# A change to a kernel

A Trainium2 kernel in raw Bass. Each change is traced through the code before it is run; then its result is given, and at the end why.

## The inputs

From the reference program:

~~~python
kernel_name = 'mk_vit_tower_d1_tok_img512_r4_83a207'
~~~

The reference program's inputs, by name, type and shape:

~~~text
x: float32 [64, 3, 112, 112]
L0_tok_W_patch: float32 [768, 128]
L0_tok_b_patch: float32 [128]
L0_tok_pos_embed: float32 [1, 49, 128]
L0_tok_W_coord: float32 [128, 8]
L0_tok_b_coord: float32 [8]
L0_tok_W_spinor: float32 [128, 4]
L0_tok_b_spinor: float32 [4]
L0_tok_W_embed: float32 [8, 128]
L0_tok_b_embed: float32 [128]
L0_tok_ln_gamma: float32 [128]
L0_tok_ln_beta: float32 [128]
L0_tok_W_out: float32 [128, 128]
L0_tok_b_out: float32 [128]
L0_attn_Lambda_re: float32 [128, 64]
L0_attn_Lambda_im: float32 [128, 64]
L0_attn_P: float32 [128, 64, 2]
L0_attn_B: float32 [128, 64, 2]
L0_attn_C: float32 [128, 64, 2]
L0_attn_D: float32 [128]
L0_attn_log_step: float32 [128]
L0_ffn_gate_w: float32 [8, 128]
L0_ffn_gate_b: float32 [8]
L0_ffn_sw1: float32 [2, 512, 128]
L0_ffn_sb1: float32 [2, 512]
L0_ffn_sw2: float32 [2, 128, 512]
L0_ffn_sb2: float32 [2, 128]
L0_ffn_rw1: float32 [8, 512, 128]
L0_ffn_rb1: float32 [8, 512]
L0_ffn_rw2: float32 [8, 128, 512]
L0_ffn_rb2: float32 [8, 128]
~~~

## The kernel

This version passes the check below. Parts that the changes do not touch are left out, as marked.

~~~python
from contextlib import ExitStack
import concourse.bass as bass
from concourse import mybir
F32 = mybir.dt.float32
F32R = mybir.dt.float32r
F16 = mybir.dt.float16
BF16 = mybir.dt.bfloat16
I32 = mybir.dt.int32
U32 = mybir.dt.uint32
ALU = mybir.AluOpType
ACT = mybir.ActivationFunctionType
AX = mybir.AxisListType
# ... lines 13 to 15 left out
D = 128
# ... lines 17 to 20 left out
NS, E = 2, 8
NX = NS + E
T = B * L
PAIR = 2 * L
NPAIR = B // 2
GP = 4
GT = GP * PAIR
NG = T // GT
TILES = 4
TI = B // TILES
TR = TI * NH
HR = TR // 2
KT = C * 2
HP = D // 2
CH = HP // TILES
CONV_H = 16
CONVS = D // CONV_H
HB = 4
HALF = HB // 2
W_OUT = 3
W_CONV = 12
W_END = 17
LN_EPS = 1e-5
KIND = 8
BLK = 256
NQ = (2 * T + E * 127) // 128
NDBL = 24
NB = NDBL + NQ - 2 * NDBL
SLOTS = NQ * 128
TILES_OF = BLK // 128
NSH = NG * NS
RW = FO + F + FO * D + D
NJ = NPAIR * 2
JG = 16
NCNT = (T + BLK - 1) // BLK
# ... lines 56 to 68 stand in the diff
S_TURN = 3
V_BPATCH, V_GAMMA, V_BETA, V_RB2 = 0, 1, 2, 3
V_SB2 = V_RB2 + E
V_B1 = V_SB2 + NS
NV = V_B1 + NX * FO
LOW = 32
def tiles_of(i):
    return TILES_OF if i < NDBL else 1
def first_of(i):
    return TILES_OF * i - max(0, i - NDBL)
def moved(i, n):
    return 16 * sum(tiles_of(k) for k in range(i % n, i + 1, n))
def tower(nc, x, W_patch, b_patch, pos_embed, W_coord, b_coord, W_spinor, b_spinor, W_embed, b_embed,
          ln_gamma, ln_beta, W_out, b_out, Lambda_re, Lambda_im, P_, B_, C_, D_, log_step,
          gate_w, gate_b, sw1, sb1, sw2, sb2, rw1, rb1, rw2, rb2, c_ident, c_tan, c_dft, out):
    ctx = ExitStack()
    with ctx:
        base = (nc.sbuf_base + 31) // 32 * 32
        end = {}
        def place(name, shape, region, dt=F32):
            size = 2 if dt in (F16, BF16) else 4
            for n in shape[1:]:
                size *= n
            at = end[region]
            end[region] = (at + size + 31) // 32 * 32
            return nc.alloc_sbuf_tensor_at(name, shape, dt, offset=at)
        def region(name, start, size):
            end[name] = start
            return start + size
        def sem(name):
            return ctx.enter_context(nc.semaphore(name))
        at = base
        SA, SB_, SC, SH = 2 * NX * F * 8, PAIR * D * 4, 2 * NX * F * 4, NPAIR * D * 4
        region("w", at, SA); at = region("a", at, SA)
        region("y", at, SB_); region("b1", at, 0); at = region("b", at, SB_)
        region("su", at, SC); region("cv", at, 0); region("st", at, SC); at = region("g", at, SC)
        base_h = at
        at = region("h", at, SH)
        region("x", at, SH); at = region("u", at, SH)
        region("k", at, 0)
# ... lines 109 to 127 left out
        lsraw = place("lsraw", [HP, 2], "su")
        lsrep = place("lsrep", [HP, 2, N], "su")
        kk = place("kk", [L, D, KIND], "a")
        kf = place("kf", [128, CH // 4 * L], "a")
        zeros = place("zeros", [L, D], "su")
        Wp = place("Wp", [128, KT, D], "a")
        wout = place("wout", [D, D], "a")
        wce = place("wce", [D, D], "a")
        assert end["a"] <= base + SA, (end["a"] - base, SA)
        ws1 = place("ws1", [D, NS, 2, F], "w", F32R)
        tab = place("tab", [128, E, RW], "w")
        ws2 = place("ws2", [128, NS, FO * D], "w")
        wb = [place(f"wb{i}", [128, RW], "w") for i in range(WB)]
        rbb = place("rbb", [128, E, D], "w")
        colf = place("colf", [PAIR, 128], "w")
        pidf = place("pidf", [128, 1], "w")
        steps = place("steps", [PAIR, 2, NCNT], "w")
        starts = place("starts", [1, NB], "w")
        anew = place("anew", [PAIR, 2, E], "w")
        idf = place("idf", [PAIR, NPAIR], "w")
        dump = place("dump", [128, NQ], "w")
        allone = place("allone", [PAIR, PAIR], "w", BF16)
        keep = place("keep", [PAIR, E, NPAIR + 1], "w")
        rowof = place("rowof", [PAIR, 128, JG], "w", F16)
        assert end["w"] <= base + SA, (end["w"] - base, SA)
# ... lines 153 to 162 stand in the diff
        tops = place("tops", [PAIR, 2, NPAIR], "y")
        red = place("red", [PAIR, NPAIR], "y")
        cwk = place("cwk", [PAIR, 2, NPAIR], "y")
        sel = place("sel", [PAIR, E, NPAIR], "y", BF16)
        cum = place("cum", [PAIR, E, NPAIR + 1], "y", BF16)
        run = place("run", [PAIR, E, NPAIR + 1], "y")
        ranks = place("ranks", [PAIR, E, NPAIR], "y")
        low = place("low", [PAIR, PAIR], "y", BF16)
        cnt = place("cnt", [PAIR, E], "y")
        blocks = place("blocks", [PAIR, 2, E], "y")
        bupto = place("bupto", [PAIR, 2, E], "y")
        shiftby = place("shiftby", [PAIR, E], "y")
        ends2 = place("ends2", [PAIR, E], "y")
        limit = place("limit", [PAIR, E], "y")
        singles = place("singles", [PAIR, 1], "y")
        onward = place("onward", [PAIR, E], "y")
        over = place("over", [PAIR, E, NPAIR], "y")
        ownlast = place("ownlast", [1, NB], "y")
        ownsum = place("ownsum", [1, NB], "y")
        ownint = place("ownint", [1, NB], "y", I32)
        pos = place("pos", [PAIR, 2, NPAIR], "y")
        posi = place("posi", [PAIR, NJ], "y", I32)
        posq = place("posq", [PAIR, NJ], "y", I32)
        qh = place("qh", [PAIR, NJ], "y", F16)
        rh = place("rh", [PAIR, NJ], "y", F16)
        idh = place("idh", [PAIR, NPAIR], "y", F16)
        inv = place("inv", [128, 2, NQ], "y")
        who = place("who", [128, NQ], "y")
        flag = place("flag", [128, NQ], "y")
# ... lines 192 to 202 stand in the diff
        ymx = [place(f"ymx{i}", [PAIR, GP, D], "x") for i in range(4)]
        assert end["x"] <= end["u"] + SH, (end["x"], end["u"])
        Vr = place("Vr", [128, HP, KIND], "b1")
        Vq = place("Vq", [128, HP, KIND], "b1")
        VR = place("VR", [128, CH, 2 * KIND], "b1")
        VQ = place("VQ", [128, CH, 2 * KIND], "b1")
        bT = place("bT", [128, CH, L], "b1")
        dT = place("dT", [128, CH, L], "b1")
        end["kt"] = end["b1"]
        kt = place("kt", [L, 12, D], "kt")
        RT = place("RT", [128, CH, L], "b1")
        QT = place("QT", [128, CH, L], "b1")
        prod = place("prod", [128, 14, HP], "su")
        par = place("par", [128, 8, HP], "b1")
        skip = place("skip", [L, D], "b1")
        assert end["b1"] <= end["b"] - SB_ // 2, (end["b1"], end["b"])
        raw1 = place("raw1", [128, NX * FO, D], "st")
        raw2 = place("raw2", [D, NX, F], "st")
        cv = [place(f"cv{i}", [128, 4 * PAIR], "cv") for i in range(2)]
        gf = [place(f"gf{i}", [128, FO, GT], "g") for i in range(2)]
        Bm = [place(f"Bm{i}", [PAIR, 128, JG], "g", F16) for i in range(2)]
        Am = [place(f"Am{i}", [PAIR, NQ, JG], "g", F16) for i in range(2)]
        Av = [place(f"Av{i}", [PAIR, NQ, JG], "g", F16) for i in range(2)]
        ym = [place(f"ymg{i}", [PAIR, GP, D], "g") for i in range(4)]
        ym = [(ym if c % 2 == 0 else ymx)[c // 2] for c in range(NG)]
# ... lines 228 to 239 stand in the diff
        bsp = place("bsp", [PAIR, DS], "k")
        gbb = place("gbb", [PAIR, E], "k")
        gwT = place("gwT", [D, E], "k")
        vcol = place("vcol", [D, NV], "k")
        posb = place("posb", [D, L], "k")
        sb2s = place("sb2s", [D, 1], "k")
        tan2 = place("tan2", [128, L], "k")
        tcol = place("tcol", [L, 1], "k")
        dft = place("dft", [L, 2 * L], "k")
        s2 = place("s2", [128, HP], "k")
        a1 = place("a1", [128, HP], "k")
        a2 = place("a2", [128, HP], "k")
        eps = place("eps", [PAIR, 2 * GP], "k")
        mhalf = place("mhalf", [PAIR, 2 * GP], "k")
        mv = [place(f"mv{i}", [PAIR, 2 * GP, 2], "k") for i in range(2)]
        st = [place(f"st{i}", [PAIR, 2 * GP, 6], "k") for i in range(2)]
        rstd = [place(f"rstd{i}", [PAIR, 2 * GP], "k") for i in range(2)]
        shift = place("shift", [PAIR, 2 * GP], "k")
        sp = place("sp", [PAIR, 2 * GP, DS], "k")
        k0 = place("k0", [PAIR, 2 * GP], "k")
        none = place("none", [PAIR, 2 * GP], "k")
        ones = place("ones", [LOW + 1, PAIR], "k", F32R)
        bhl = place("bhl", [LOW + 1, 2, D], "k", F32R)
        ksb = place("ksb", [L, D], "k")
        rev = place("rev", [PAIR, E], "k")
        assert end["k"] <= nc.sbuf_usable_end, (end["k"], nc.sbuf_usable_end)
        kpad = nc.dram_tensor("kpad", [HB, 2 * L, D // HB], F32).ap()
        yd = nc.dram_tensor("yd", [T, D], F32).ap()
        rd = nc.dram_tensor("rd", [2 * T + SLOTS, D], F32).ap()
        bank = [ctx.enter_context(nc.psum_tensor(f"bank{i}", [128, 512], F32)) for i in range(8)]
        ld_par, ld_tok, ld_vec, ld_wp = sem("ld_par"), sem("ld_tok"), sem("ld_vec"), sem("ld_wp")
        ld_x = [sem(f"ld_x{c}") for c in range(C)]
        ld_raw, ld_skip, ld_zero, ld_zero0 = sem("ld_raw"), sem("ld_skip"), sem("ld_zero"), sem("ld_zero0")
        ld_rbb = sem("ld_rbb")
        ld_toep = [sem(f"ld_toep{i}") for i in range(HB)]
        ld_w = [sem(f"ld_w{i}") for i in range(WB)]
# ... lines 276 to 282 stand in the diff
        zero_ready, coef_ready, pool_const = sem("zero_ready"), sem("coef_ready"), sem("pool_const")
        bias_ready = sem("bias_ready")
        b_ready, sq_ready, rec_ready, q_ready = (sem(n) for n in ("b_ready", "sq_ready", "rec_ready", "q_ready"))
        cauchy_done, kf_ready, kf_T, kk_ready, at_ready, k_T, k_ready = (sem(n) for n in (
            "cauchy_done", "kf_ready", "kf_T", "kk_ready", "at_ready", "k_T", "k_ready"))
        tp_done = [sem(f"tp_done{i}") for i in range(2)]
        tp_copied = [sem(f"tp_copied{i}") for i in range(2)]
        x_sorted = [sem(f"x_sorted{c}") for c in range(C)]
        proj_done, xT_ready, a_done, mani_read, xtok_ready, xtok_used, xn_ready = (
            [sem(f"{n}{i}") for i in range(2)] for n in
            ("proj_done", "xT_ready", "a_done", "mani_read", "xtok_ready", "xtok_used", "xn_ready"))
        xnT_done, xnT_ready, wout_done, h_ready, u_ready = (
            [sem(f"{n}{i}") for i in range(2)] for n in
            ("xnT_done", "xnT_ready", "wout_done", "h_ready", "u_ready"))
        stats_ready, rstd_ready = ([sem(f"{n}{i}") for i in range(2)] for n in ("stats_ready", "rstd_ready"))
        w_T, w_hi, w_lo, biases_in = sem("w_T"), sem("w_hi"), sem("w_lo"), sem("biases_in")
        conv_done, conv_copied, conv_T, conv_read = sem("conv_done"), sem("conv_copied"), sem("conv_T"), sem("conv_read")
        stats2, rstd2, y_T, y_in, yh_ready, yl_ready = (sem(n) for n in ("stats2", "rstd2", "y_T", "y_in", "yh_ready", "yl_ready"))
        y_ready = [sem(f"y_ready{i}") for i in range(2)]
        gate_done, lg_ready, exp_ready, sel_ready, rank_T, rank_read = (sem(n) for n in (
            "gate_done", "lg_ready", "exp_ready", "sel_ready", "rank_T", "rank_read"))
        sort_const, sort_tables, own_ready, hot_ready, inv_T, idx_ready = (sem(n) for n in (
            "sort_const", "sort_tables", "own_ready", "hot_ready", "inv_T", "idx_ready"))
        up_done, act_done, split_done, down_done = sem("up_done"), sem("act_done"), sem("split_done"), sem("down_done")
        acc_ready, sum_T, h_added = sem("acc_ready"), sem("sum_T"), sem("h_added")
        tin_done, x_ready, og_ready = (sem(n) for n in ("tin_done", "x_ready", "og_ready"))
        scl_ready, out_ready = sem("scl_ready"), sem("out_ready")
        block = ctx.enter_context(nc.Block())
        def weights(i):
            if i < NS:
                return ws1[:, i, 0, :]
            if i < NX:
                return tab[:, i - NS, FO:FO + F]
            if i < NX + NS:
                return ws2[:, i - NX, :]
            return tab[:, i - NX - NS, FO + F:FO + F + FO * D]
        def shared_at(q):
            return 0 <= q < NU and ORDER[q] < NSH
        def routed_at(q):
            return 0 <= q < NU and ORDER[q] >= NSH
        def width(q):
            return GT if ORDER[q] < NSH else 128 * tiles_of(ORDER[q] - NSH)
        def bias1(n, o):
            if n < NSH:
                at = V_B1 + FO * (n % NS) + o
                return vcol[:, at:at + 1]
            return wb[(n - NSH) % WB][:, o:o + 1]
# ... lines 330 to 337 left out
        def cauchy_b(engine, ops, k):
            ops.tensor_tensor(bT[:, :, :], over_l(s2, k), tan2[:, :].unsqueeze(1).broadcast_to([128, CH, L]), ALU.mult)
# ... lines 340 to 348 left out
        def _(sp_):
            def load_x(k, c):
                src = x[bass.ds(TI * k, TI), c].rearrange("b (p i) w -> b p (i w)", p=NH)
                sp_.dma_start(Xc[c][:, :], src).then_inc(ld_x[c], 16)
            def load(dst, src, s):
                sp_.dma_start(dst, src).then_inc(s, 16)
# ... lines 355 to 371 left out
            sp_.wait_ge(zero_ready, 1)
            sp_.dma_start(kpad[:, L:2 * L, :].rearrange("b l d -> l b d"),
                          zeros[:, :].rearrange("l (b d) -> l b d", b=HB)).then_inc(st_zero, 16)
            sp_.dma_start(skip[L - 1:L, :], D_.unsqueeze(0)).then_inc(ld_skip, 16)
            with sp_.Fori(1, TILES) as k:
                for c in range(C):
                    sp_.wait_ge(x_sorted[c], k)
                    load_x(k, c)
            sp_.wait_ge(bias_ready, 1)
            sp_.wait_ge(st_zero, 16)
            for dst, src in ((raw1[:, 0:NS * FO, :], sw1), (raw1[:, NS * FO:NX * FO, :], rw1)):
                sp_.dma_start(dst, src.rearrange("e (o p) d -> p (e o) d", p=128)).then_inc(ld_raw, 16)
            for dst, src in ((raw2[:, 0:NS, :], sw2), (raw2[:, NS:NX, :], rw2)):
                sp_.dma_start(dst, src.rearrange("e d f -> d e f")).then_inc(ld_raw, 16)
            sp_.wait_ge(st_zero, 16)
            def zero_block(b, lo, hi, s):
                src = kpad[lo:hi, L:2 * L, :].rearrange("b l h -> b (l h)").unsqueeze(0).broadcast_to([L, hi - lo, L * D // HB])
                dst = Tt[b * L:(b + 1) * L, lo:hi, b * L:(b + 1) * L, :].rearrange("m b l h -> m b (l h)")
                sp_.dma_start(dst, src).then_inc(s, 16)
            def toeplitz(block):
                for b in range(2):
                    src = bass.AP(kpad.tensor, block * 2 * L * (D // HB), [[D // HB, L], [1, L * D // HB]])
                    dst = Tt[b * L:(b + 1) * L, block, (1 - b) * L:(2 - b) * L, :].rearrange("m l h -> m (l h)")
                    sp_.dma_start(dst, src).then_inc(ld_toep[block], 16)
            zero_block(0, HALF, HB, ld_zero)
            sp_.wait_ge(cauchy_done, TILES)
            zero_block(1, 0, HB, ld_zero)
            sp_.wait_ge(k_ready, 1)
            sp_.dma_start(kpad[:, 0:L, :].rearrange("b l d -> l b d"), ksb[:, :].rearrange("l (b d) -> l b d", b=HB)).then_inc(st_k, 16)
            sp_.wait_ge(st_k, 16)
            for block in range(HALF, HB):
                toeplitz(block)
            zero_block(0, 0, HALF, ld_zero0)
            for block in range(HALF):
                toeplitz(block)
            for half in range(2):
                sp_.wait_ge(proj_done[half], TILES)
            sp_.dma_start(rbb[:, :, :], rb2.unsqueeze(0).broadcast_to([128, E, D])).then_inc(ld_rbb, 16)
            def store_y(c):
                sp_.wait_ge(y_ready[c % 2], c // 2 + 1)
                dst_ = yd.rearrange("(i p) d -> i p d", p=NPAIR)[:, GP * c:GP * (c + 1), :]
                sp_.dma_start(dst_, ym[c][:, :, :]).then_inc(st_y, 16)
            def load_weights(i):
                e = sp_.value_load(ownint[0:1, i:i + 1], min_val=0, max_val=E - 1)
                if i >= WB:
                    sp_.wait_ge(og_ready, i - WB + 1)
                sp_.dma_start(wb[i % WB][:, :], tab[:, bass.ds(e, 1), :].rearrange("p e f -> p (e f)")).then_inc(ld_w[i % WB], 16)
            def load_routed(c):
                if c == 0:
                    for i in range(2):
                        sp_.wait_ge(scattered[i], moved(NB - 2 + i, 2))
                if c >= RKS:
                    sp_.wait_ge(out_ready, c - RKS + 1)
                part = rd[0:2 * T, :].rearrange("(i p k) d -> i p k d", p=NPAIR, k=2)[:, GP * c:GP * (c + 1), :, :]
                sp_.dma_start(rk[c % RKS][:, :, :, :], part).then_inc(ld_r[c % RKS], 16)
# ... lines 427 to 433 stand in the diff
            sp_.wait_ge(w_hi, 2 * NX)
            sp_.wait_ge(biases_in, 1)
            for i in range(NB):
                load_weights(i)
            for c in range(RKS):
                load_routed(c)
            for c in range(NG):
# ... lines 441 to 448 stand in the diff
                pool.dma_start(dst, src).then_inc(ld_vec, 16)
            load(prow[:, :], pos_embed[0])
            for at, src in ((V_BPATCH, rows(b_patch)), (V_GAMMA, rows(ln_gamma)), (V_BETA, rows(ln_beta)), (V_RB2, rb2),
                            (V_SB2, sb2), (V_B1, sb1.rearrange("e (o p) -> (e o) p", p=128)),
                            (V_B1 + NS * FO, rb1.rearrange("e (o p) -> (e o) p", p=128))):
                load(vrows[at:at + src.shape[0], :], src)
            load(wcrow[:, :], W_coord)
            load(gwrow[:, :], gate_w)
            load(we[:, :], W_embed)
            load(bccol[:, :], b_coord.unsqueeze(1))
            nc.gpsimd.memset(skip[:, :], 0.0)
            nc.gpsimd.memset(zeros[:, :], 0.0).then_inc(zero_ready, 1)
            nc.gpsimd.memset(VR[:, :, :], 0.0)
            nc.gpsimd.memset(VQ[:, :, :], 0.0)
            for e in range(E):
                nc.gpsimd.memset(rev[:, e:e + 1], float(E - e))
            nc.gpsimd.memset(none[:, :], 0.0)
            nc.gpsimd.memset(eps[:, :], LN_EPS)
            nc.gpsimd.memset(mhalf[:, :], -0.5).then_inc(pool_const, 1)
            pool.wait_ge(pool_const, 1)
            def inv_std(i, n):
                nc.gpsimd.tensor_tensor(rstd[i][:, 0:n], mv[i][:, 0:n, 1], eps[:, 0:n], ALU.add)
                pool.drain()
                return nc.gpsimd.tensor_tensor(rstd[i][:, 0:n], rstd[i][:, 0:n], mhalf[:, 0:n], ALU.pow)
            def shifts(i, n):
                pool.drain()
                nc.gpsimd.tensor_tensor(shift[:, 0:n], mv[i][:, 0:n, 0], rstd[i][:, 0:n], ALU.mult)
                pool.drain()
                return nc.gpsimd.tensor_tensor(shift[:, 0:n], none[:, 0:n], shift[:, 0:n], ALU.subtract)
            for k in range(TILES + 1):
                if k < TILES:
# ... lines 480 to 489 left out
                    nc.gpsimd.tensor_tensor(RT[:, :, :], dT[:, :, :], over_l(a1, k), ALU.mult)
                    nc.gpsimd.tensor_tensor(QT[:, :, :], dT[:, :, :], bT[:, :, :], ALU.mult).then_inc(q_ready, 1)
# ... lines 492 to 516 left out
            for c in range(NG // 2):
                pool.wait_ge(stats2, 2 * (c + 1))
                cols = slice(2 * GP * c, 2 * GP * (c + 1))
                G.tensor_tensor(rs2[:, cols], mv2[:, cols, 1], eps[:, :], ALU.add)
# ... lines 521 to 523 left out
                G.tensor_tensor(sf2[:, cols], mv2[:, cols, 0], rs2[:, cols], ALU.mult)
# ... lines 525 to 540 left out
            pool.wait_ge(st_y, 16 * NG)
# ... lines 542 to 548 left out
        def _(act):
# ... lines 550 to 645 left out
                               bank[3 + 4 * (i % 2)][:, 0:4 * PAIR].rearrange("p (s t) -> p s t", s=4)[:, :, ::-1]).then_inc(conv_copied, 1)
                high_weights(conv_weights(i), conv_weights(i + 1))
            def norm(c):
                act.wait_ge(rstd2, c // 2 + 1)
                for g in range(GP):
                    p = GP * c + g
                    last = nc.scalar.activation(ym[c][:, g, :], h[:, p, :], ACT.Identity, scale=rs2[:, p:p + 1], bias=sf2[:, p:p + 1])
                last.then_inc(y_ready[c % 2], 1)
            def keep_y(c):
                act.wait_ge(y_T, c + 1)
                nc.scalar.copy(y32(c), bank[5 + (c + 1) % 2][:, 0:GT]).then_inc(y_in, 1)
            def high_y(c):
                act.wait_ge(y_in, c + 1)
                nc.scalar.copy(yh[:, tokens(c)], y32(c)).then_inc(yh_ready, 1)
            def gelu(q):
                n = ORDER[q]
                for o in range(FO):
                    act.wait_ge(up_done, FO * q + o + 1)
                    if o == 0 and q >= 2:
                        act.wait_ge(down_done, q - 1)
                    nc.scalar.activation(gf[q % 2][:, o, 0:width(q)], bank[o][:, 0:width(q)], ACT.Gelu, bias=bias1(n, o)).then_inc(act_done, 1)
            def total(c):
                act.wait_ge(down_done, AT[NS * c + NS - 1] + 1)
                if c >= 1:
                    act.wait_ge(sum_T, c)
# ... lines 671 to 677 stand in the diff
                    last = nc.scalar.mul(scl[c % 2][:, g, :], rk[c % RKS][:, g, 0, :], cwk[:, 0, p:p + 1])
                last.then_inc(scl_ready, 1)
            high_weights(W_END, 2 * NX)
            norm(0)
            norm(2)
            keep_y(0)
            keep_y(1)
            norm(4)
            keep_y(2)
            keep_y(3)
            norm(6)
            for c in range(4, NG):
                keep_y(c)
            high_y(0)
            high_y(1)
            gelu(0)
            for q in range(NU):
                if shared_at(q - 1) and ORDER[q - 1] % NS == NS - 1:
                    total(ORDER[q - 1] // NS)
                if q == S_EXP:
                    act.wait_ge(lg_ready, 1)
                    nc.scalar.activation(pr[:, :, :], lg[:, :, :], ACT.Exp)
                    nc.scalar.activation(cwk[:, :, :], tops[:, :, :], ACT.Exp).then_inc(exp_ready, 1)
                if q + 1 < NU:
                    gelu(q + 1)
# ... lines 703 to 709 stand in the diff
            V = nc.vector
            dve.wait_ge(ld_par, 16 * 8)
            V.tensor_copy(lsrep[:, :, :], lsraw[:, :].unsqueeze(2).broadcast_to([HP, 2, N])).then_inc(lsrep_ready, 1)
            dve.wait_ge(par_T, 1)
            V.tensor_copy(par[:, :, :].rearrange("p a b -> p (a b)"), bank[7][:, :])
            dve.drain()
            Pr, Pi, Br, Bi, Cr, Ci, Lr, Li = (par[:, i, :] for i in range(8))
            V.tensor_scalar(a1[:, :], Lr, -1.0, 1e-4, ALU.mult, ALU.max)
            dve.drain()
            V.tensor_tensor(a2[:, :], a1[:, :], a1[:, :], ALU.mult)
            def cauchy_r(k):
                dve.wait_ge(sq_ready, k + 1)
                V.tensor_tensor(dT[:, :, :], dT[:, :, :], over_l(a2, k), ALU.add)
                dve.drain()
                V.reciprocal(dT[:, :, :], dT[:, :, :]).then_inc(rec_ready, 1)
            def token_stats(i, at, src):
                for g in range(GP):
                    V.bn_stats(st[i][:, at + g, :], src(g))
                dve.drain()
                for g in range(GP):
                    last = V.bn_aggr(mv[i][:, at + g, :], st[i][:, at + g, :])
                return last
            def evacuate_x(k, half, first):
                dve.wait_ge(proj_done[half], k + 1)
                if not first:
                    dve.wait_ge(a_done[half], k)
                V.tensor_tensor(xT[half][:, :].rearrange("p (b h w) -> p b h w", b=HR // NH, h=NH),
                                bank[2 + half][:, 0:GT].rearrange("p (w b h) -> p b h w", w=NH, h=NH),
                                posb[:, :].rearrange("p (h w) -> p h w", h=NH).unsqueeze(1).broadcast_to([D, HR // NH, NH, NH]),
                                ALU.add).then_inc(xT_ready[half], 1)
            def spinors(k):
                dve.wait_ge(a_done[1], k + 1)
                V.tensor_tensor(sp[:, :, :], bank[7][0:PAIR, GT:GT + 2 * GP * DS].rearrange("p (g s) -> p g s", s=DS),
                                bsp[:, :].unsqueeze(1).broadcast_to([PAIR, 2 * GP, DS]), ALU.add)
                dve.drain()
                V.tensor_tensor(sp[:, :, :], sp[:, :, :], sp[:, :, :], ALU.mult)
                dve.drain()
                V.tensor_reduce(k0[:, :], sp[:, :, :], AX.X, ALU.add)
                dve.drain()
            def enhance(k, half):
                dve.wait_ge(xtok_ready[half], k + 1)
                for g in range(GP):
                    last = V.scalar_tensor_tensor(xe[half][:, g, :], bank[4 + half][0:PAIR, g * D:(g + 1) * D],
                                                  k0[:, GP * half + g:GP * half + g + 1], xtok[half][:, g, :], ALU.mult, ALU.add)
# ... lines 754 to 758 left out
            def first_norm(k):
                dve.wait_ge(rstd_ready[0], k + 1)
                for half in range(2):
                    for g in range(GP):
                        n = GP * half + g
                        last = V.tensor_scalar(xe[half][:, g, :], xe[half][:, g, :], mv[0][:, n, 0:1], rstd[0][:, n:n + 1],
                                               ALU.subtract, ALU.mult)
# ... lines 766 to 775 left out
            def root_products():
                dve.wait_ge(kk_ready, TILES)
                tt(0, r01, r10, ALU.mult); tt(1, i01, i10, ALU.mult); tt(2, r01, i10, ALU.mult); tt(3, i01, r10, ALU.mult)
                V.tensor_scalar(t[4], r11, 1.0, None, ALU.add); tt(5, i11, i11, ALU.mult)
                dve.drain()
                tt(6, t[0], t[1], ALU.subtract); tt(7, t[2], t[3], ALU.add); tt(8, t[4], t[4], ALU.mult)
                dve.drain()
            def at_roots():
                tt(8, t[8], t[5], ALU.add); tt(0, t[6], t[4], ALU.mult); tt(1, t[7], i11, ALU.mult)
                tt(2, t[7], t[4], ALU.mult); tt(3, t[6], i11, ALU.mult)
                dve.drain()
                V.reciprocal(t[8], t[8]); tt(0, t[0], t[1], ALU.add); tt(2, t[2], t[3], ALU.subtract)
                dve.drain()
                tt(0, t[0], t[8], ALU.mult); tt(2, t[2], t[8], ALU.mult)
# ... lines 790 to 792 left out
                V.tensor_scalar(t[1], t[2], tcol[:, 0:1], None, ALU.mult); V.tensor_scalar(t[3], t[0], tcol[:, 0:1], None, ALU.mult)
                dve.drain()
                tt(10, t[0], t[1], ALU.subtract)
                V.tensor_tensor(t[11], t[2], t[3], ALU.add).then_inc(at_ready, 1)
# ... lines 797 to 800 left out
            def expert_biases():
                V.tensor_copy(tab[:, :, 0:FO], vcol[:, V_B1 + FO * NS:V_B1 + FO * NX].rearrange("p (e o) -> p e o", o=FO))
# ... lines 803 to 828 left out
            for i, (p, q) in enumerate(products):
                V.tensor_tensor(prod[:, i, :], p, q, ALU.mult)
            V.memset(Vr[:, :, KIND - 1], 0.0)
            dve.drain()
            for i in range(7):
                V.tensor_tensor(Vr[:, :, i], prod[:, 2 * i, :], prod[:, 2 * i + 1, :], ALU.subtract if i in (1, 3, 5) else ALU.add)
# ... lines 835 to 837 left out
            V.tensor_scalar(Vq[:, :, 1:KIND:2], Vr[:, :, 0:KIND:2], -1.0, None, ALU.mult).then_inc(coef_ready, 1)
# ... lines 839 to 844 left out
            V.tensor_scalar(posb[:, :], bank[5][:, 64:64 + L], vcol[:, V_BPATCH:V_BPATCH + 1], None, ALU.add)
            V.tensor_tensor(sb2s[:, :], vcol[:, V_SB2:V_SB2 + 1], vcol[:, V_SB2 + 1:V_SB2 + 2], ALU.add)
# ... lines 847 to 852 left out
            for at in (0, LOW):
                row = slice(at, at + 1)
                V.memset(ones[row, :].bitcast(F32), 1.0)
                V.tensor_tensor(brow[row, 0, :], brow[row, 0, :], bank[6][row, D:2 * D], ALU.add)
# ... lines 857 to 871 left out
            low_weights(1, NS)
            dve.wait_ge(rstd_ready[1], TILES)
            for g in range(GP):
                n = GP + g
                p = 2 * GP * (TILES - 1) + n
                last = V.tensor_scalar(u[:, p, :], h[:, p, :], mv[1][:, n, 0:1], rstd[1][:, n:n + 1], ALU.subtract, ALU.mult)
            last.then_inc(u_ready[1], 1)
            expert_biases()
            for i in range(CONVS):
                dve.wait_ge(conv_T, i + 1)
                part = h[:, :, conv_channel(i):conv_channel(i) + CONV_H]
                V.tensor_tensor(part, part, bank[4 + i % 3][0:PAIR, :].rearrange("p (c g) -> p g c", c=CONV_H),
                                ALU.add).then_inc(conv_read, 1)
# ... lines 885 to 897 left out
            def norm(c):
                dve.wait_ge(rstd2, c // 2 + 1)
                for g in range(GP):
                    p = GP * c + g
                    last = V.tensor_scalar(ym[c][:, g, :], h[:, p, :], mv2[:, p, 0:1], rs2[:, p:p + 1], ALU.subtract, ALU.mult)
                last.then_inc(y_ready[c % 2], 1)
            def add_shared(c):
                dve.wait_ge(sum_T, c + 1)
                part = h[:, GP * c:GP * (c + 1), :]
                V.tensor_tensor(part, part, bank[5][0:PAIR, :].rearrange("p (g d) -> p g d", g=GP), ALU.add).then_inc(h_added, 1)
            def wide(v):
                return v.unsqueeze(2).broadcast_to([PAIR, NPAIR, E])
            def pick(k, values):
# ... lines 911 to 914 left out
                V.tensor_tensor(tie[:, :, :], eq[:, :, :], rev[:, :].unsqueeze(1).broadcast_to([PAIR, NPAIR, E]), ALU.mult)
# ... lines 916 to 920 left out
            def choose():
                dve.wait_ge(gate_done, NG)
                V.tensor_tensor(lg[:, :, :], bank[7][0:PAIR, 0:NPAIR * E].rearrange("p (g e) -> p g e", e=E),
                                gbb[:, :].unsqueeze(1).broadcast_to([PAIR, NPAIR, E]), ALU.add)
                dve.drain()
                pick(0, lg)
                V.scalar_tensor_tensor(pr[:, :, :], hots[:, 0, :, :], -3e38, lg[:, :, :], ALU.mult, ALU.add)
# ... lines 928 to 931 left out
                V.tensor_tensor(sel[:, :, :], one, two, ALU.add)
                V.tensor_tensor(run[:, :, 1:NPAIR + 1], one, two, ALU.add)
                dve.drain()
                flat = run[:, :, :].rearrange("t e p -> t (e p)")
                V.tensor_tensor_scan(flat, keep[:, :, :].rearrange("t e p -> t (e p)"), flat, 0.0, ALU.mult, ALU.add)
# ... lines 937 to 942 left out
            def shares():
                dve.wait_ge(exp_ready, 1)
                V.tensor_reduce(red[:, :], pr[:, :, :], AX.X, ALU.add)
# ... lines 946 to 948 left out
                V.tensor_tensor(cwk[:, :, :], cwk[:, :, :], red[:, :].unsqueeze(1).broadcast_to([PAIR, 2, NPAIR]), ALU.mult)
            def sort_places():
# ... lines 951 to 956 left out
                V.tensor_reduce(blocks[:, :, :], more[:, :, :, :], AX.X, ALU.add)
# ... lines 958 to 960 left out
                V.tensor_tensor_scan(bupto[:, :, :].rearrange("t k e -> t (k e)"), anew[:, :, :].rearrange("t k e -> t (k e)"),
                                     blocks[:, :, :].rearrange("t k e -> t (k e)"), 0.0, ALU.mult, ALU.add)
                dve.drain()
                V.tensor_scalar(singles[:, :], bupto[:, 0, E - 1:E], float(TILES_OF), float(TILES_OF * NDBL), ALU.mult, ALU.max)
                V.tensor_tensor(blocks[:, :, :], bupto[:, :, :], blocks[:, :, :], ALU.subtract)
                V.tensor_scalar(limit[:, :], bupto[:, 0, :], float(BLK), None, ALU.mult)
                V.tensor_scalar(ends2[:, :], bupto[:, 0, :], float(TILES_OF), None, ALU.mult)
                dve.drain()
                V.tensor_scalar(shiftby[:, :], blocks[:, 0, :], float(BLK), None, ALU.mult)
                V.tensor_scalar(onward[:, :], blocks[:, 1, :], singles[:, 0:1], 128.0, ALU.add, ALU.mult)
                dve.drain()
                V.tensor_tensor(ranks[:, :, :], bank[7][0:PAIR, 256:512].rearrange("t (e p) -> t e p", e=E),
                                shiftby[:, :].unsqueeze(2).broadcast_to([PAIR, E, NPAIR]), ALU.add).then_inc(rank_read, 1)
                V.tensor_tensor(onward[:, :], onward[:, :], limit[:, :], ALU.subtract)
                V.tensor_scalar(bupto[:, 1, :], bupto[:, 1, :], singles[:, 0:1], None, ALU.add)
# ... lines 976 to 980 left out
                V.tensor_tensor(over[:, :, :], over[:, :, :], onward[:, :].unsqueeze(2).broadcast_to([PAIR, E, NPAIR]), ALU.mult)
# ... lines 982 to 984 left out
                V.tensor_tensor(ranks[:, :, :], ranks[:, :, :], over[:, :, :], ALU.add)
                V.tensor_reduce(ownsum[:, :], owner[:, :, :, :].rearrange("o b k e -> o b (k e)"), AX.X, ALU.add)
                V.tensor_scalar(ownlast[:, :], starts[:, :], singles[0:1, 0:1], float(E), ALU.is_ge, ALU.mult)
                dve.drain()
                V.tensor_tensor(ownsum[:, :], ownsum[:, :], ownlast[:, :], ALU.subtract)
                for k, to in enumerate((eq, tie)):
                    V.tensor_tensor(to[:, :, :], hots[:, k, :, :], ranks[:, :, :].rearrange("t e p -> t p e"), ALU.mult)
                dve.drain()
                for k, of_ in enumerate((eq, tie)):
                    V.tensor_reduce(pos[:, k, :], of_[:, :, :], AX.X, ALU.add)
# ... lines 995 to 1004 left out
            def one_hots(g):
# ... lines 1006 to 1012 left out
                V.tensor_tensor(Av[b][:, :, :], Am[b][:, :, :], ids.unsqueeze(1).broadcast_to([PAIR, NQ, JG]), ALU.mult).then_inc(hot_ready, 1)
            def slot_tokens():
# ... lines 1015 to 1017 left out
                V.tensor_tensor(who[:, :], inv[:, 0, :], inv[:, 1, :], ALU.add)
                V.tensor_scalar(inv[:, 1, :], inv[:, 1, :], 0.0, None, ALU.not_equal)
                dve.drain()
                V.tensor_scalar(flag[:, :], who[:, :], 0.0, None, ALU.is_gt)
                V.scalar_tensor_tensor(inv[:, 0, :], who[:, :], 0.0, dump[:, :], ALU.is_equal, ALU.mult)
                dve.drain()
                V.scalar_tensor_tensor(srcf[:, :], who[:, :], float(T // 2), flag[:, :], ALU.add, ALU.subtract)
                V.tensor_tensor(inv[:, 0, :], inv[:, 0, :], inv[:, 1, :], ALU.add)
                dve.drain()
                V.tensor_copy(take[:, :], srcf[:, :])
                V.scalar_tensor_tensor(give[:, :], srcf[:, :], 2.0, inv[:, 0, :], ALU.mult, ALU.add).then_inc(idx_ready, 1)
            def keep_x(i):
                dve.wait_ge(tin_done, i + 1)
                if i >= 2:
                    dve.wait_ge(up_done, FO * (AT[NSH + i - 2] + 1))
                n = 128 * tiles_of(i)
                V.tensor_copy(x32[i % 2][:, 0:n], bank[6][:, 0:n]).then_inc(x_ready, 1)
            def rows_out(i):
                dve.wait_ge(down_done, AT[NSH + i] + 1)
                if i >= 2:
                    dve.wait_ge(scattered[i % 2], moved(i - 2, 2))
                n = tiles_of(i)
                V.tensor_tensor(og[i % 2][:, 0:n, :], bank[7][:, 0:n * D].rearrange("p (t d) -> p t d", d=D),
                                wb[i % WB][:, FO + F + FO * D:RW].unsqueeze(1).broadcast_to([128, n, D]), ALU.add).then_inc(og_ready, 1)
            def combine(c):
                dve.wait_ge(ld_r[c % RKS], 16 * (c // RKS + 1))
                for g in range(GP):
# ... lines 1045 to 1054 stand in the diff
            for c in range(4, 6):
                second_stats(c)
            norm(3)
            for c in range(6, NG):
                second_stats(c)
            norm(5)
            dve.wait_ge(sort_const, 1)
            V.tensor_scalar(low[:, :], colf[:, 0:PAIR], pidf[0:PAIR, 0:1], None, ALU.is_gt)
            V.scalar_tensor_tensor(idh[:, :], idf[:, :], 0.0, idf[:, :], ALU.is_ge, ALU.add).then_inc(sort_tables, 1)
            norm(7)
            low_y(0)
            choose()
            low_y(1)
            for q in range(NU):
                if shared_at(q - 2) and ORDER[q - 2] % NS == NS - 1:
                    add_shared(ORDER[q - 2] // NS)
                if routed_at(q - 1):
                    rows_out(ORDER[q - 1] - NSH)
                if q == AT[NSH] - 1:
                    keep_x(0)
                if routed_at(q + 1) and ORDER[q + 1] - NSH < NB - 1:
                    keep_x(ORDER[q + 1] - NSH + 1)
# ... lines 1077 to 1082 stand in the diff
                    one_hots(1)
                if q == S_TURN - 1:
                    one_hots(2)
                    one_hots(3)
                if q == S_TURN:
                    slot_tokens()
                if q == S_TURN + 1:
                    shares()
            for c in range(NG):
                if AT[NS * c + NS - 1] >= NU - 2:
# ... lines 1093 to 1099 stand in the diff
            MM, TP = nc.tensor.matmul, nc.tensor.transpose
            def to_columns(dst, src):
                rows_ = src.shape[0]
                return TP(dst, src, ident[0:rows_, 0:rows_])
            pe.wait_ge(ld_par, 16 * 8)
            for i, src in enumerate((praw[:, :, 0], praw[:, :, 1], braw[:, :, 0], braw[:, :, 1], craw[:, :, 0], craw[:, :, 1],
                                     lre[:, :], lim[:, :])):
                last = to_columns(bank[7][:, i * HP:(i + 1) * HP], src)
            last.then_inc(par_T, 1)
            pe.wait_ge(lsrep_ready, 1)
            to_columns(bank[4][:, 0:HP], lsrep[:, :, :].rearrange("p b n -> p (b n)")).then_inc(ls_T, 1)
            def transpose_patches(k, t, first):
                c, top = t // 2, t % 2
                if top == 0:
                    pe.wait_ge(x_sorted[c], k + 1)
                src = Xr[c][:, :, top * 8:top * 8 + 8, :].rearrange("r w i j -> r w (i j)")
                for i, (lo, hi) in enumerate(((0, 4), (4, NH))):
                    if not (first and t == 0):
                        pe.wait_ge(tp_copied[i], KT * k + t)
                    if t == 0 and i == 1 and not first:
                        pe.wait_ge(kf_ready, k)
                    for w in range(lo, hi):
                        last = to_columns(bank[i][:, (w - lo) * TR:(w - lo + 1) * TR], src[:, w, :])
                    last.then_inc(tp_done[i], 1)
            def project(k, t, first):
# ... lines 1125 to 1214 left out
            def transpose_weights(lo, hi):
                for i in range(lo, hi):
                    if i >= 3:
                        pe.wait_ge(w_hi, i - 2)
                    if 3 <= i < NS + 3:
# ... lines 1220 to 1287 left out
            def three(dst_, hi_w, lo_w, hi_x, lo_x, start, stop):
                MM(dst_, hi_w, hi_x, start=start, stop=False)
                MM(dst_, hi_w, lo_x, start=False, stop=False)
                return MM(dst_, lo_w, hi_x, start=False, stop=stop)
            def up(q):
                n = ORDER[q]
                i, c = n - NSH, n // NS
                if n < NSH:
# ... lines 1296 to 1299 left out
                for o in range(FO):
# ... lines 1301 to 1303 left out
                    if n < NSH:
                        last = three(bank[o][:, 0:GT], ws1[:, n % NS, 0, part], ws1[:, n % NS, 1, part], yh[:, tokens(c)], yl[:, tokens(c)],
# ... lines 1306 to 1309 left out
            def down_shared(q):
                n = ORDER[q]
                begin, last_ = n % NS == 0, n % NS == NS - 1
                if begin and n >= NS:
                    pe.wait_ge(acc_ready, n // NS)
                for o in range(FO):
                    pe.wait_ge(act_done, FO * q + o + 1)
                    last = MM(bank[4][:, 0:GT], ws2[:, n % NS, o * D:(o + 1) * D], gf[q % 2][:, o, :], start=begin and o == 0,
                              stop=last_ and o == FO - 1)
                last.then_inc(down_done, 1)
            def down_routed(q):
                i = ORDER[q] - NSH
# ... lines 1322 to 1360 left out
            for c in range(NG):
# ... lines 1362 to 1364 left out
            gate(NG - 1)
            pe.wait_ge(w_hi, 2 * NX)
            pe.wait_ge(w_lo, NS)
            up(0)
            for q in range(NU):
# ... lines 1370 to 1372 left out
                if q == AT[NSH] - 1:
                    transpose_in(0)
                if q + 1 < NU:
# ... lines 1376 to 1378 left out
                if routed_at(q + 1) and ORDER[q + 1] - NSH < NB - 1:
                    transpose_in(ORDER[q + 1] - NSH + 1)
                if shared_at(q):
# ... lines 1382 to 1384 left out
                if shared_at(q - 1) and ORDER[q - 1] % NS == NS - 1:
                    transpose_sum(ORDER[q - 1] // NS)
            if shared_at(NU - 1) and ORDER[NU - 1] % NS == NS - 1:
                transpose_sum(ORDER[NU - 1] // NS)
# ... lines 1389 to 1419 left out
~~~

## The check

Each version is built for the chip and then run in the instruction-level simulator with its race detector on. The run must end, and the outputs must be finite and agree with the reference within bounds. A version can fail by a data race, a semaphore race, a deadlock, NaN or inf, wrong values, a read of memory that it has not written, or a refusal by the build. The simulator fills memory that was never written with NaN and refuses most reads of bytes that still belong to an earlier tile.

## Change 1, to the kernel above

~~~diff
--- before.py
+++ after.py
@@ -56,13 +56,17 @@
 AHEAD = 4
 WB = 3
 RKS = 4
+OSB = 4
 LEAD = 6
-EVERY = 3
+EVERY = 4
+LAST = 3
+ALONE = 4
 ORDER = list(range(LEAD))
 for _i in range(NB):
     ORDER.append(NSH + _i)
-    if _i % EVERY == EVERY - 1 and LEAD + _i // EVERY < NSH:
+    if _i % EVERY == EVERY - 1 and LEAD + _i // EVERY < NSH - LAST:
         ORDER.append(LEAD + _i // EVERY)
+ORDER += [n for n in range(NSH) if n not in ORDER]
 AT = {n: q for q, n in enumerate(ORDER)}
 NU = len(ORDER)
 S_EXP = 2
@@ -153,10 +157,10 @@
         Tt = place("Tt", [PAIR, HB, PAIR, D // HB], "b")
         region("rk", end["y"], 0)
         yh = place("yh", [D, T], "y", F32R)
+        region("rk2", end["y"], 0)
         region("yf", end["y"], 0)
         yl = place("yl", [D, T], "y", F32R)
         yf = place("yf", [D, T], "yf")
-        rk_end = end["y"]
         acc = place("acc", [D, GT], "y")
         lg, pr, eq, tie = (place(n, [PAIR, NPAIR, E], "y") for n in ("lg", "pr", "eq", "tie"))
         hots = place("hots", [PAIR, 2, NPAIR, E], "y")
@@ -192,11 +196,13 @@
         take = place("take", [128, NQ], "y", U32)
         srcf = place("srcf", [128, NQ], "y")
         give = place("give", [128, NQ], "y", U32)
+        scl = [place(f"scl{i}", [PAIR, GP, D], "y") for i in range(2)]
         st2 = place("st2", [PAIR, NPAIR, 6], "y")
         mv2 = place("mv2", [PAIR, NPAIR, 2], "y")
         rs2 = place("rs2", [PAIR, NPAIR], "y")
         sf2 = place("sf2", [PAIR, NPAIR], "y")
         assert end["y"] <= end["b"], (end["y"], end["b"])
+        region("xo", end["x"], 0)
         xg = [place(f"xg{i}", [128, TILES_OF, D], "x") for i in range(AHEAD)]
         x32 = [place(f"x32{i}", [D, BLK], "x") for i in range(2)]
         og = [place(f"og{i}", [128, TILES_OF, D], "x") for i in range(2)]
@@ -228,12 +234,10 @@
         more = place("more", [PAIR, 2, E, NCNT], "g")
         owner = place("owner", [1, NB, 2, E], "g")
         assert end["g"] <= base_h, (end["g"], base_h)
+        osb = [place(f"osb{i}", [PAIR, GP, D], "xo") for i in range(OSB)]
         h = place("h", [PAIR, NPAIR, D], "h")
         u = place("u", [PAIR, NPAIR, D], "u")
-        rk = [place(f"rk{i}", [PAIR, GP, 2, D], "rk") for i in range(RKS)]
-        scl = [place(f"scl{i}", [PAIR, GP, D], "rk") for i in range(2)]
-        osb = [place(f"osb{i}", [PAIR, GP, D], "rk") for i in range(2)]
-        assert end["rk"] <= rk_end, (end["rk"], rk_end)
+        rk = [place(f"rk{i}", [PAIR, GP, 2, D], ("rk", "rk2")[i // 2]) for i in range(RKS)]
         ident = place("ident", [128, 128], "k")
         wsp = place("wsp", [D, DS], "k")
         brow = place("brow", [LOW + 1, 2, D], "su")
@@ -276,7 +280,7 @@
         gathered = [sem(f"gathered{i}") for i in range(AHEAD)]
         scattered = [sem(f"scattered{i}") for i in range(2)]
         ld_r = [sem(f"ld_r{i}") for i in range(RKS)]
-        st_zero, st_k, st_out = sem("st_zero"), sem("st_k"), [sem(f"st_out{i}") for i in range(2)]
+        st_zero, st_k, st_out = sem("st_zero"), sem("st_k"), [sem(f"st_out{i}") for i in range(OSB)]
         st_y = sem("st_y")
         lsrep_ready, par_T, ls_T, vec_T = sem("lsrep_ready"), sem("par_T"), sem("ls_T"), sem("vec_T")
         wcT_ready, wce_T, tok_const, s2_ready = sem("wcT_ready"), sem("wce_T"), sem("tok_const"), sem("s2_ready")
@@ -427,7 +431,7 @@
             def store(c):
                 sp_.wait_ge(out_ready, c + 1)
                 dst_ = out.rearrange("b l d -> (b l) d")[GT * c:GT * (c + 1), :].rearrange("(p i) d -> i p d", p=GP)
-                sp_.dma_start(dst_, osb[c % 2][:, :, :]).then_inc(st_out[c % 2], 16)
+                sp_.dma_start(dst_, osb[c % OSB][:, :, :]).then_inc(st_out[c % OSB], 16)
             for c in range(NG):
                 store_y(c)
             sp_.wait_ge(own_ready, 1)
@@ -441,8 +445,8 @@
                 store(c)
                 if c + RKS < NG:
                     load_routed(c + RKS)
-            for i in range(2):
-                sp_.wait_ge(st_out[i], 16 * NG // 2)
+            for i in range(OSB):
+                sp_.wait_ge(st_out[i], 16 * NG // OSB)
         @block.gpsimd
         def _(pool):
             def load(dst, src):
@@ -671,7 +675,7 @@
                 nc.scalar.activation(acc[:, :], bank[4][:, 0:GT], ACT.Identity, bias=sb2s[:, 0:1]).then_inc(acc_ready, 1)
             def scale_routed(c):
                 act.wait_ge(ld_r[c % RKS], 16 * (c // RKS + 1))
-                if c >= 2:
+                if c >= ALONE + 2:
                     act.wait_ge(out_ready, c - 1)
                 for g in range(GP):
                     p = GP * c + g
@@ -703,7 +707,9 @@
                 for c in range(2, NG):
                     if max(0, AT[NS * c] - 4) == q:
                         high_y(c)
-            for c in range(NG):
+            if shared_at(NU - 1):
+                total(ORDER[NU - 1] // NS)
+            for c in range(ALONE, NG):
                 scale_routed(c)
         @block.vector
         def _(dve):
@@ -1045,10 +1051,16 @@
                     p = GP * c + g
                     V.scalar_tensor_tensor(h[:, p, :], rk[c % RKS][:, g, 1, :], cwk[:, 1, p:p + 1], h[:, p, :], ALU.mult, ALU.add)
                 dve.drain()
-                dve.wait_ge(scl_ready, c + 1)
-                if c >= 2:
-                    dve.wait_ge(st_out[c % 2], 16 * (c // 2))
-                V.tensor_tensor(osb[c % 2][:, :, :], h[:, GP * c:GP * (c + 1), :], scl[c % 2][:, :, :], ALU.add).then_inc(out_ready, 1)
+                if c >= OSB:
+                    dve.wait_ge(st_out[c % OSB], 16 * (c // OSB))
+                if c < ALONE:
+                    for g in range(GP):
+                        p = GP * c + g
+                        last = V.scalar_tensor_tensor(osb[c % OSB][:, g, :], rk[c % RKS][:, g, 0, :], cwk[:, 0, p:p + 1], h[:, p, :], ALU.mult, ALU.add)
+                    last.then_inc(out_ready, 1)
+                    return
+                dve.wait_ge(scl_ready, c - ALONE + 1)
+                V.tensor_tensor(osb[c % OSB][:, :, :], h[:, GP * c:GP * (c + 1), :], scl[c % 2][:, :, :], ALU.add).then_inc(out_ready, 1)
             for c in range(4):
                 second_stats(c)
             norm(1)
@@ -1077,6 +1089,9 @@
                 for c in range(2, NG):
                     if max(0, AT[NS * c] - 3) == q:
                         low_y(c)
+                for c in range(ALONE):
+                    if q == NU - 2 + c // 2:
+                        combine(c)
                 if q == 0:
                     sort_places()
                     one_hots(0)
@@ -1093,7 +1108,7 @@
                     add_shared(c)
             if ORDER[NU - 1] >= NSH:
                 rows_out(ORDER[NU - 1] - NSH)
-            for c in range(NG):
+            for c in range(ALONE, NG):
                 combine(c)
         @block.tensor
         def _(pe):
~~~

### Trace

1. The hunks, in order.
 - Constants: `OSB = 4`, `EVERY = 4`, `LAST = 3`, `ALONE = 4`; `ORDER`, and so `AT`, changes.
 - Region `rk2` starts after `yh`; `rk_end` goes.
 - `scl` moves to fresh `y` bytes; region `xo` starts at `xg0`.
 - Four `osb` tiles go in `xo`; `rk0`/`rk1` lie over `yh`, `rk2`/`rk3` over `yl`; an assert goes.
 - `st_out` becomes four semaphores; the stores and final waits follow.
 - ACT: `scale_routed` runs for c = 4..7, with a trailing `total`.
 - DVE: `combine` has two forms; c = 0..3 run inside the q loop, 4..7 after it.

2. Sizes. `one_hots(0..3)` with `JG = 16` gives NJ = 64 and NPAIR = 32. Taking L = 64 would give GT = 512, but `bank[7][0:PAIR, GT:GT + 2 * GP * DS]` needs columns past GT, so GT is below 512. With NH = 7: L = 49, PAIR = 98, GT = 392, T = 3136, NG = 8, NSH = 16. Then NQ = (6272+1016)//128 = 56 and NB = 32. An even NB also agrees with `scattered[i]` being compared with `moved(NB - 2 + i, 2)`; an odd NB would swap the parities.

3. `ORDER`. 0..5 sit at q 0..5. Routed block i sits at 6 + i + min(i//4, 7). Shared 6 is at 10, 7 at 15, 11 at 35, 12 at 40. At i = 31, 6 + 7 = 13 fails `< NSH - LAST`, so nothing is inserted. Routed 28..31 sit at 41..44, and the appended 13, 14, 15 at 45, 46, 47. NU = 48 and each unit appears once.

4. Is every chunk's total, transpose and add still made?
 - Chunk 6 (unit 13, q 45): ACT `total(6)` at q = 46, PE `transpose_sum(6)` at q = 46, DVE `add_shared(6)` at q = 47.
 - Chunk 7 (unit 15, q 47): the ACT loop ends without it, and the new `if shared_at(NU - 1)` issues `total(7)`. PE has `transpose_sum` after its loop. DVE's `AT[...] >= NU - 2` is 47 >= 46, so `add_shared(7)` runs. For chunk 6, 45 >= 46 is false, so it is not added twice.

5. Can the tail deadlock? PE `down_shared(46)` waits `acc_ready` 7. ACT `total(6)` at q = 46 waits `down_done` 46, given by q = 45, and `sum_T` 6, from chunk 5 long before. ACT then does `gelu(47)`, needing `down_done` 46. `total(7)` waits `down_done` 48 and `sum_T` 7. If `transpose_sum(7)` waits for the previous read of bank 5 (its body is left out), `add_shared(6)` at DVE q = 47 gives it. No cycle.

6. Can DVE block in `combine(0)` at q = 46 before it has supplied what the load needs? `ld_r[0]` comes from `load_routed(0)`, which waits for all scatters. The last needs `rows_out(31)`: `routed_at(q - 1)` with `ORDER[44]` places it at q = 45, one trip earlier, waiting `down_done` 45. SP's `load_weights(31)` waits `og_ready` 29, also earlier. The last `keep_x(31)` is at q = 42 and `low_y(7)` at 46 - 3 = 43. Loads 0..3 wait on no `out_ready`. The pool's scatter body is left out; the printed producers precede the wait.

7. Does `rk` overwrite shared inputs still to be read? Units 13, 14, 15 run after routed data may arrive. `yh` is 3136·4 = 12544 bytes, a chunk 1568. `rk0` and `rk1` take 2·4096 = 8192 bytes. Chunk 6 starts at 6·1568 = 9408 and chunk 7 at 10976, above 8192. `rk2` and `rk3` cover the first 8192 bytes of `yl`, with the same result.
 Chunk 5, bytes 7840..9408, is partly covered. Its last reader is unit 11 at q 35. `rows_out(31)` waits `down_done` 45, and the Trainium skill, on the TensorE page, says MATMULs start and complete in program order. The chain `down_done`, `og_ready`, scatter, `scattered`, SP load orders it. Unit 12 reads chunk 6, outside the overlay.

8. `osb` over `x` memory. `xg` is 4·1024 bytes, `x32` 2·1024, `og` 2·1024: 8192. Four `osb` tiles of 2048 take exactly that, stopping before `ymx`. `osb[0]` and `osb[1]` lie on `xg`, `osb[2]` on `x32`, `osb[3]` on `og`.
 Could a scatter still be reading `og` when `combine(3)` writes? `load_routed(0)` waits both `scattered` totals: odd blocks have 12·2 + 4 = 28 tiles, hence 448, and even blocks the same. SP issues loads 1..3 after that, and DVE waits on each load. The DMA page of the Trainium skill says only the full count shows the data landed; these are full counts. PE reads of `xg` and `x32` end before `down_done` 45.

9. Output slots. c = 4 waits `st_out[0]` >= 16·1, the store of chunk 0; c = 7 waits `st_out[3]` >= 16. `store(4)` cannot issue until `out_ready` 5, after that wait. Final waits are 16·8//4 = 32, two stores each. No increments from two outstanding stores mix.

10. `rk` reuse. `load_routed(4)` waits `out_ready` 1, raised by the last of `combine(0)`'s four fused ops; its slot-1 reads precede a drain. ACT no longer reads chunks 0..3, so `out_ready` covers all readers. c = 4 waits `ld_r[0]` >= 32 on both ACT and DVE, and the first 16 landed before load 4 was issued.

11. `scl`. ACT c = 4 gives `scl_ready` 1, and DVE waits c - 4 + 1 = 1; c = 7 pairs with 4. Overwriting `scl[0]` at c = 6 waits `out_ready` 5, which `combine(4)` raises; c = 7 waits 6. The condition `c >= ALONE + 2` fits. ACT's read of `cwk` is ordered after `shares()` through `out_ready` and `ld_r`.

12. New DVE operands. `scalar_tensor_tensor` reads `rk[...][:, g, 0, :]`, a [98, 1] scalar and `h`, and writes `osb`, all SBUF from partition 0. The Trainium skill warns that a same-engine read after write can be stale, but `dve.drain()` stands between the `h` update and this read. `add_shared(0..3)` finish by q = 17 (unit 7 is at 15), before any combine; `add_shared(7)` precedes `combine(7)`, with drains between. Addition order matches: h plus slot 1, then slot 0 scaled.

13. Space in `y`. Printed tiles: `yh`+`yl` 25088, `acc` 1568, four score tiles 4096, `hots` 2048, the small tiles through `give` about 8384, `scl` 4096, statistics 1280: about 46560 bytes. `y` shares its bytes with `b` and has 50176, so the printed tiles fit under the assert on `end["y"]`. Lines 109 to 127 might place more in `y`; they are left out. The growth is 4096 bytes, and by the printed tiles 3616 of the 50176 remain.

14. Earlier schedule changes. `high_y(3)` moves to q = 6 and `low_y(3)` to q = 7, before unit 6 at 10. For c = 7 they are at 42 and 43, before unit 14's up phase, issued at q = 45. `keep_x(j+1)` waits for the up phase of block j-1, still issued earlier. These all derive from `AT`.

15. Forecast. No fault follows from the printed lines. The riskiest access is the routed load into `yh`/`yl` while units 13 to 15 still run; 8192 <= 9408 closes it, with `rows_out(31)` at q = 45 before `combine(0)` at q = 46. What remains is the unprinted pool and PE bodies. The version should pass.

Verdict before the run: it passes the check (chance of passing: 88 in 100).

### Result

The version passed the check. It also gave the right result on a Trainium2 chip.

## Why change 1 passed

A near version deadlocked:

~~~text
DeadlockException: Deadlock detected!
simulate(): machine quiescent with 14 timeline(s) still parked — deadlock:
  The program has branches, so an instruction said to be still to come may never run.
  Core 0: PE is stuck at I-5351 (EventSemaphore, just before kernel.py:1350): acc_ready (Sem226) is 7 and must be >= 8. Everything found on this core that adds to it has run; ACT I-2331 (Activation, kernel.py:675) is the last in program order.
  Core 0: SP is stuck at I-889 (DMACopy, kernel.py:434): out_ready (Sem233) is 4 and 
~~~

From that version to this one:

~~~diff
--- before.py
+++ after.py
@@ -708,4 +708,6 @@
                     if max(0, AT[NS * c] - 4) == q:
                         high_y(c)
+            if shared_at(NU - 1):
+                total(ORDER[NU - 1] // NS)
             for c in range(ALONE, NG):
                 scale_routed(c)
~~~

The easiest place to break was the end of the new `ORDER`. The appended units 13, 14, 15 make shared unit 15 the last entry, at q = 47 of 48. ACT's loop calls `total` only one trip late, under `shared_at(q - 1)`, so q = 47 tests unit 14, which does not end a chunk. Chunk 7's total therefore comes only from `if shared_at(NU - 1):` and `total(ORDER[NU - 1] // NS)`. PE has a matching tail after its loop, and DVE has `add_shared` under `AT[NS * c + NS - 1] >= NU - 2`.

The near version lacks exactly ACT's two lines. Its message gives `acc_ready` 7 where 8 is needed: `total(0)` to `total(6)` ran. No printed `down_shared` wait exceeds 7, so the parked PE wait is likely the one in `transpose_sum(7)`, whose body is left out. Without it `sum_T` never reaches 8, `add_shared(7)` likely parks DVE ahead of `combine(4)`, and `out_ready` stays at 4, the four combines made inside the loop. That holds SP, likely at `store(4)`.

The deciding rule comes from code and message: each value waited for needs an increment issued on some engine. The simulator pass and the chip result are separate runs, and both were right.

The trace in hindsight. The forecast was right. Step 4 decided it: it counted `total(7)` as missing from ACT's loop and found the added tail call, the very lines the near version lacks. Step 5 then followed the waits through `down_done` 48 and `sum_T` 7. Recounts agree: NU = 48, NB = 32, 8192 overlay bytes against chunk 6 at 9408, scatter totals of 448, and 46560 bytes in `y`. Steps 5 and 6 rested partly on left-out PE and Pool bodies, step 13 on lines 109 to 127, and step 14 on when `up` is issued. The pass settles these for the simulated run. The message's need for `acc_ready` 8 also agrees with NG = 8, which step 2 inferred from shapes.

To carry over. When a reordered schedule puts a different kind of unit last, list for each engine the work it does one or two trips late, and check that each has a tail call after its loop. Compare the final semaphore count each consumer needs with the increments actually issued.
